# Interleaving of the two matmul layers in the tensor engine's schedule for the last MoE block (`d_pe`)

A Trainium2 kernel in raw Bass, reviewed for correctness before it was run.

## The reference

~~~python
import numpy as np
import jax
import jax.numpy as jnp
def _softmax(x, axis=-1):
    return jax.nn.softmax(x, axis=axis)
def _gelu(x):
    return jax.nn.gelu(x, approximate=True)
def _silu(x):
    return jax.nn.silu(x)
def _sigmoid(x):
    return jax.nn.sigmoid(x)
def _layernorm(x, axis=-1, eps=1e-05):
    m = jnp.mean(x, axis=axis, keepdims=True)
    v = jnp.var(x, axis=axis, keepdims=True)
    return (x - m) / jnp.sqrt(v + eps)
def _scatter_add(tgt, idx, src, axis=0):
    return tgt.at[idx].add(src)
def _segment_sum(src, seg, n):
    return jax.ops.segment_sum(src, seg, n)
kernel_name = 'mk_xattn_ffn_d2_seqx_r4_552c55'
def setup_inputs(seed: int=0):
    np.random.seed(seed)
    _w = jnp.asarray
    def _rec_inputs():
        import jax
        import jax.numpy as jnp
        _rk = jax.random.key(seed)
        x = -0.0003929 + 0.9999 * jax.random.normal(jax.random.fold_in(_rk, 1), (4, 512, 256), jnp.float32)
        _lenS = 512 - jax.random.randint(jax.random.fold_in(_rk, 7), (4,), 0, max(1, 512 // 4) + 1, jnp.int32)
        _lenS2 = 1601 - jax.random.randint(jax.random.fold_in(_rk, 8), (4,), 0, max(1, 1601 // 4) + 1, jnp.int32)
        _ctx_1024P = jax.random.normal(jax.random.fold_in(_rk, 11), (4, 16, 256), jnp.float32)
        _ctx_1024c = jax.random.dirichlet(jax.random.fold_in(_rk, 511), 0.3 * jnp.ones((16,), jnp.float32), (4, 1601))
        _ctx_1024t = jnp.einsum('bsk,bkd->bsd', _ctx_1024c, _ctx_1024P)
        _ctx_1024t = _ctx_1024t * jax.lax.rsqrt(jnp.mean(jnp.square(_ctx_1024t)) + 1e-12) * 0.953939
        ctx_1024 = 2.81802e-05 + 1.00001 * (_ctx_1024t + 0.3 * jax.random.normal(jax.random.fold_in(_rk, 611), (4, 1601, 256), jnp.float32))
        _validS = jnp.arange(512)[None, :] < _lenS[:, None]
        _validS2 = jnp.arange(1601)[None, :] < _lenS2[:, None]
        _causal = jnp.tril(jnp.ones((512, 512), dtype=bool))
        mask_BxSxS2_bk1 = jnp.broadcast_to(_validS2[:, None, :], (4, 512, 1601))
        return (x, ctx_1024, mask_BxSxS2_bk1)
    x, ctx_1024, mask_BxSxS2_bk1 = _rec_inputs()
    def _L0_xattn_setup():
        import jax, jax.numpy as jnp
        import numpy as np
        B, S, H = (8, 512, 256)
        key = jax.random.key(seed)
        ks = jax.random.split(key, 12)
        s = 1.0 / np.sqrt(H)
        return {'_q': jax.random.normal(ks[0], (B, S, H), jnp.float32), '_kv': jax.random.normal(ks[1], (B, S, H), jnp.float32), 'W_kv': jax.random.normal(ks[2], (H, 2 * H), jnp.float32) * s, 'b_kv': jnp.zeros((2 * H,), jnp.float32), 'W_q': jax.random.normal(ks[3], (H, H), jnp.float32) * s, 'b_q': jnp.zeros((H,), jnp.float32), 'W1': jax.random.normal(ks[4], (H, 4 * H), jnp.float32) * s, 'b1': jnp.zeros((4 * H,), jnp.float32), 'W2': jax.random.normal(ks[5], (4 * H, H), jnp.float32) * (1.0 / np.sqrt(4 * H)), 'b2': jnp.zeros((H,), jnp.float32)}
    _L0_xattn_all = _L0_xattn_setup()
    _L0_xattn_in = {k: v for k, v in _L0_xattn_all.items() if k in ('W_kv', 'b_kv', 'W_q', 'b_q', 'W1', 'b1', 'W2', 'b2')}
    del _L0_xattn_all
    def _L0_ffn_setup():
        import jax, jax.numpy as jnp
        import numpy as np
        B, S, D = (2, 256, 256)
        E, K, I = (8, 2, 256)
        LIMIT = 7.0
        ALPHA = 1.702
        def _swiglu(t, limit):
            glu = jnp.minimum(t[..., ::2], limit)
            lin = jnp.clip(t[..., 1::2], -limit, limit)
            return glu * jax.nn.sigmoid(ALPHA * glu) * (lin + 1.0)
        key = jax.random.key(seed)
        k0, k1, k2, k3 = jax.random.split(key, 4)
        return {'x': jax.random.normal(k0, (B, S, D), jnp.float32), 'norm_w': jnp.ones((D,), jnp.float32), 'gate_w': jax.random.normal(k1, (E, D), jnp.float32) / np.sqrt(D).astype(np.float32), 'gate_b': jnp.zeros((E,), jnp.float32), 'mlp1_w': jax.random.normal(k2, (E, 2 * I, D), jnp.float32) / np.sqrt(D).astype(np.float32), 'mlp1_b': jnp.zeros((E, 2 * I), jnp.float32), 'mlp2_w': jax.random.normal(k3, (E, D, I), jnp.float32) / np.sqrt(I).astype(np.float32), 'mlp2_b': jnp.zeros((E, D), jnp.float32)}
    _L0_ffn_all = _L0_ffn_setup()
    _L0_ffn_in = {k: v for k, v in _L0_ffn_all.items() if k in ('norm_w', 'gate_w', 'gate_b', 'mlp1_w', 'mlp1_b', 'mlp2_w', 'mlp2_b')}
    del _L0_ffn_all
    def _L1_xattn_setup():
        import jax, jax.numpy as jnp
        import numpy as np
        DIM = 256
        HEADS = 16
        DIM_HEAD = 64
        INNER = HEADS * DIM_HEAD
        B, N = (2, 512)
        key = jax.random.key(seed)
        ks = jax.random.split(key, 8)
        q = jax.random.normal(ks[0], (B, N, DIM), dtype=jnp.float32)
        k = jax.random.normal(ks[1], (B, N, DIM), dtype=jnp.float32)
        v = jax.random.normal(ks[2], (B, N, DIM), dtype=jnp.float32)
        causal = jnp.triu(jnp.ones((N, N), dtype=jnp.bool_), k=1)
        mask = jnp.broadcast_to(causal, (B, N, N))
        s = 0.02
        Wq = jax.random.normal(ks[3], (DIM, INNER), dtype=jnp.float32) * s
        Wk = jax.random.normal(ks[4], (DIM, INNER), dtype=jnp.float32) * s
        Wv = jax.random.normal(ks[5], (DIM, INNER), dtype=jnp.float32) * s
        Wo = jax.random.normal(ks[6], (INNER, DIM), dtype=jnp.float32) * s
        bo = jnp.zeros((DIM,), dtype=jnp.float32)
        return {'q': q, 'k': k, 'v': v, 'mask': mask, 'Wq': Wq, 'Wk': Wk, 'Wv': Wv, 'Wo': Wo, 'bo': bo}
    _L1_xattn_all = _L1_xattn_setup()
    _L1_xattn_in = {k: v for k, v in _L1_xattn_all.items() if k in ('Wq', 'Wk', 'Wv', 'Wo', 'bo')}
    del _L1_xattn_all
    def _L1_ffn_setup():
        import jax, jax.numpy as jnp
        import numpy as np
        B, S, D = (4, 128, 256)
        E, K, H = (64, 8, 64)
        ES, HS = (2, 512)
        key = jax.random.key(seed)
        ks = jax.random.split(key, 8)
        scale = 0.02
        rn = lambda k, shape, s: jax.random.normal(k, shape, jnp.float32) * s
        return {'x': rn(ks[0], (B, S, D), 1.0), 'router_w': rn(ks[1], (D, E), scale), 'router_b': jnp.zeros((E,), jnp.float32), 'w1': rn(ks[2], (E, D, H), scale), 'b1': jnp.zeros((E, H), jnp.float32), 'w2': rn(ks[3], (E, H, D), scale), 'b2': jnp.zeros((E, D), jnp.float32), 'sw1': rn(ks[4], (ES, D, HS), scale), 'sb1': jnp.zeros((ES, HS), jnp.float32), 'sw2': rn(ks[5], (ES, HS, D), scale), 'sb2': jnp.zeros((ES, D), jnp.float32)}
    _L1_ffn_all = _L1_ffn_setup()
    _L1_ffn_in = {k: v for k, v in _L1_ffn_all.items() if k in ('router_w', 'router_b', 'w1', 'b1', 'w2', 'b2', 'sw1', 'sb1', 'sw2', 'sb2')}
    del _L1_ffn_all
    return {'x': x, 'ctx_1024': ctx_1024, 'mask_BxSxS2_bk1': mask_BxSxS2_bk1, 'L0_xattn_W_kv': _L0_xattn_in['W_kv'], 'L0_xattn_b_kv': _L0_xattn_in['b_kv'], 'L0_xattn_W_q': _L0_xattn_in['W_q'], 'L0_xattn_b_q': _L0_xattn_in['b_q'], 'L0_xattn_W1': _L0_xattn_in['W1'], 'L0_xattn_b1': _L0_xattn_in['b1'], 'L0_xattn_W2': _L0_xattn_in['W2'], 'L0_xattn_b2': _L0_xattn_in['b2'], 'L0_ffn_norm_w': _L0_ffn_in['norm_w'], 'L0_ffn_gate_w': _L0_ffn_in['gate_w'], 'L0_ffn_gate_b': _L0_ffn_in['gate_b'], 'L0_ffn_mlp1_w': _L0_ffn_in['mlp1_w'], 'L0_ffn_mlp1_b': _L0_ffn_in['mlp1_b'], 'L0_ffn_mlp2_w': _L0_ffn_in['mlp2_w'], 'L0_ffn_mlp2_b': _L0_ffn_in['mlp2_b'], 'L1_xattn_Wq': _L1_xattn_in['Wq'], 'L1_xattn_Wk': _L1_xattn_in['Wk'], 'L1_xattn_Wv': _L1_xattn_in['Wv'], 'L1_xattn_Wo': _L1_xattn_in['Wo'], 'L1_xattn_bo': _L1_xattn_in['bo'], 'L1_ffn_router_w': _L1_ffn_in['router_w'], 'L1_ffn_router_b': _L1_ffn_in['router_b'], 'L1_ffn_w1': _L1_ffn_in['w1'], 'L1_ffn_b1': _L1_ffn_in['b1'], 'L1_ffn_w2': _L1_ffn_in['w2'], 'L1_ffn_b2': _L1_ffn_in['b2'], 'L1_ffn_sw1': _L1_ffn_in['sw1'], 'L1_ffn_sb1': _L1_ffn_in['sb1'], 'L1_ffn_sw2': _L1_ffn_in['sw2'], 'L1_ffn_sb2': _L1_ffn_in['sb2']}
def reference(x, ctx_1024, mask_BxSxS2_bk1, L0_xattn_W_kv, L0_xattn_b_kv, L0_xattn_W_q, L0_xattn_b_q, L0_xattn_W1, L0_xattn_b1, L0_xattn_W2, L0_xattn_b2, L0_ffn_norm_w, L0_ffn_gate_w, L0_ffn_gate_b, L0_ffn_mlp1_w, L0_ffn_mlp1_b, L0_ffn_mlp2_w, L0_ffn_mlp2_b, L1_xattn_Wq, L1_xattn_Wk, L1_xattn_Wv, L1_xattn_Wo, L1_xattn_bo, L1_ffn_router_w, L1_ffn_router_b, L1_ffn_w1, L1_ffn_b1, L1_ffn_w2, L1_ffn_b2, L1_ffn_sw1, L1_ffn_sb1, L1_ffn_sw2, L1_ffn_sb2):
    import jax
    import jax.numpy as jnp
    def _L0_xattn_ref(_q, _kv, W_kv, b_kv, W_q, b_q, W1, b1, W2, b2):
        import jax, jax.numpy as jnp
        import numpy as np
        B, S, H = (8, 512, 256)
        kv = _kv @ W_kv + b_kv
        k, v = jnp.split(kv, 2, axis=-1)
        q = _q @ W_q + b_q
        scores = jnp.einsum('bqh,bkh->bqk', q, k)
        attn = jax.nn.softmax(scores, axis=-1)
        out = jnp.einsum('bqk,bkh->bqh', attn, v)
        hidden = jax.nn.gelu(out @ W1 + b1, approximate=False)
        return hidden @ W2 + b2
    def _L0_ffn_ref(x, norm_w, gate_w, gate_b, mlp1_w, mlp1_b, mlp2_w, mlp2_b):
        import jax, jax.numpy as jnp
        import numpy as np
        B, S, D = (2, 256, 256)
        E, K, I = (8, 2, 256)
        LIMIT = 7.0
        ALPHA = 1.702
        def _swiglu(t, limit):
            glu = jnp.minimum(t[..., ::2], limit)
            lin = jnp.clip(t[..., 1::2], -limit, limit)
            return glu * jax.nn.sigmoid(ALPHA * glu) * (lin + 1.0)
        eps = jnp.finfo(x.dtype).eps
        h = x * jax.lax.rsqrt(jnp.mean(x * x, axis=-1, keepdims=True) + eps) * norm_w
        flat = h.reshape(-1, D)
        logits = flat @ gate_w.T + gate_b
        vals, idx = jax.lax.top_k(logits, K)
        wts = jax.nn.softmax(vals, axis=-1)
        t1 = jnp.einsum('td,efd->tef', flat, mlp1_w) + mlp1_b
        act = _swiglu(t1, LIMIT)
        y = jnp.einsum('tei,edi->ted', act, mlp2_w) + mlp2_b
        sel = jnp.take_along_axis(y, idx[:, :, None], axis=1)
        out = jnp.sum(sel * wts[:, :, None], axis=1).reshape(x.shape)
        return x + out
    def _L1_xattn_ref(q, k, v, mask, Wq, Wk, Wv, Wo, bo):
        import jax, jax.numpy as jnp
        import numpy as np
        DIM = 256
        HEADS = 16
        DIM_HEAD = 64
        INNER = HEADS * DIM_HEAD
        B, N = (2, 512)
        h, d = (HEADS, DIM_HEAD)
        scale = d ** (-0.5)
        b, n, _ = q.shape
        def heads_split(x):
            return x.reshape(b, -1, h, d).transpose(0, 2, 1, 3)
        qh = heads_split(q @ Wq)
        kh = heads_split(k @ Wk)
        vh = heads_split(v @ Wv)
        dots = jnp.einsum('bhid,bhjd->bhij', qh, kh) * scale
        mask_value = -jnp.finfo(dots.dtype).max
        dots = jnp.where(mask[:, None, :, :], mask_value, dots)
        attn = jax.nn.softmax(dots, axis=-1)
        out = jnp.einsum('bhij,bhjd->bhid', attn, vh)
        out = out.transpose(0, 2, 1, 3).reshape(b, n, h * d)
        out = out @ Wo + bo
        return out
    def _L1_ffn_ref(x, router_w, router_b, w1, b1, w2, b2, sw1, sb1, sw2, sb2):
        import jax, jax.numpy as jnp
        import numpy as np
        B, S, D = (4, 128, 256)
        E, K, H = (64, 8, 64)
        ES, HS = (2, 512)
        b_, s_, d_ = x.shape
        xf = x.reshape(-1, d_)
        probs = jax.nn.softmax(xf @ router_w + router_b, axis=-1)
        tw, ti = jax.lax.top_k(probs, K)
        tw = tw / jnp.sum(tw, axis=-1, keepdims=True)
        def body(acc, p):
            W1, B1, W2, B2, e = p
            h = jax.nn.silu(xf @ W1 + B1) @ W2 + B2
            cw = jnp.sum(jnp.where(ti == e, tw, 0.0), axis=-1)
            return (acc + cw[:, None] * h, None)
        routed, _ = jax.lax.scan(body, jnp.zeros_like(xf), (w1, b1, w2, b2, jnp.arange(w1.shape[0])))
        def shared_mlp(W1, B1, W2, B2):
            return jax.nn.silu(xf @ W1 + B1) @ W2 + B2
        shared = jnp.sum(jax.vmap(shared_mlp)(sw1, sb1, sw2, sb2), axis=0)
        return (routed + shared).reshape(b_, s_, d_)
    x = x + _L0_xattn_ref(_layernorm(x, axis=-1), ctx_1024, L0_xattn_W_kv, L0_xattn_b_kv, L0_xattn_W_q, L0_xattn_b_q, L0_xattn_W1, L0_xattn_b1, L0_xattn_W2, L0_xattn_b2)
    x = x + _L0_ffn_ref(_layernorm(x, axis=-1), L0_ffn_norm_w, L0_ffn_gate_w, L0_ffn_gate_b, L0_ffn_mlp1_w, L0_ffn_mlp1_b, L0_ffn_mlp2_w, L0_ffn_mlp2_b)
    x = x + _L1_xattn_ref(_layernorm(x, axis=-1), ctx_1024, ctx_1024, mask_BxSxS2_bk1, L1_xattn_Wq, L1_xattn_Wk, L1_xattn_Wv, L1_xattn_Wo, L1_xattn_bo)
    x = x + _L1_ffn_ref(_layernorm(x, axis=-1), L1_ffn_router_w, L1_ffn_router_b, L1_ffn_w1, L1_ffn_b1, L1_ffn_w2, L1_ffn_b2, L1_ffn_sw1, L1_ffn_sb1, L1_ffn_sw2, L1_ffn_sb2)
    return x
_drawn_inputs = setup_inputs
def setup_inputs(seed=0):
    import zlib
    import numpy as np
    out = dict(_drawn_inputs(seed))
    spreads = {'L0_xattn_b_kv': (0.0, 0.1),
     'L0_xattn_b_q': (0.0, 0.1),
     'L0_xattn_b1': (0.0, 0.1),
     'L0_xattn_b2': (0.0, 0.1),
     'L0_ffn_norm_w': (1.0, 0.2),
     'L0_ffn_gate_b': (0.0, 0.1),
     'L0_ffn_mlp1_b': (0.0, 0.1),
     'L0_ffn_mlp2_b': (0.0, 0.1),
     'L1_xattn_bo': (0.0, 0.1),
     'L1_ffn_router_b': (0.0, 0.8),
     'L1_ffn_b1': (0.0, 0.8),
     'L1_ffn_b2': (0.0, 0.554),
     'L1_ffn_sb1': (0.0, 0.602),
     'L1_ffn_sb2': (0.0, 0.1)}
    factors = {'L1_xattn_Wq': 8.0,
     'L1_xattn_Wk': 8.0,
     'L1_ffn_router_w': 4.165,
     'L1_ffn_w1': 8.0,
     'L1_ffn_w2': 8.0}
    for name, (base, spread) in spreads.items():
        noise = np.random.default_rng([zlib.crc32(name.encode()), seed]).standard_normal(out[name].shape)
        drawn = base * np.exp(spread * noise) if base else spread * noise
        out[name] = jnp.asarray(drawn.astype(out[name].dtype))
    for name, factor in factors.items():
        out[name] = (out[name] * factor).astype(out[name].dtype)
    return out
~~~

## The kernel before

This version passed the check below.

Parts that the change does not touch are left out, as marked.

~~~python
from contextlib import ExitStack
import concourse.bass as bass
from concourse import mybir
F32 = mybir.dt.float32
BF16 = mybir.dt.bfloat16
F32R = mybir.dt.float32r
U8 = mybir.dt.uint8
I32 = mybir.dt.int32
U32 = mybir.dt.uint32
ACT = mybir.ActivationFunctionType
ALU = mybir.AluOpType
AX = mybir.AxisListType
P = 128
B, S, D = 4, 512, 256
S2 = 1601
KD = D // P
QT = S // P
NT = B * QT
S2P = S2 + 1
KT = -(-S2 // P)
KLAST = S2 - (KT - 1) * P
E0, I0 = 8, 256
GR = 2
GT = NT // GR
NB = (GT * P * 2 + E0 * (P - 1)) // P
NCH = -(-NB // 4)
OWN = 14
TABLES = 3 + 8
E1, H1 = 64, 64
ES, HS = 2, 512
TOP1 = 8
G1 = E1 * H1 // 512
GS = ES * HS // 512
HEADS, DH = 16, 64
PAIRS = HEADS // 2
WIN = S2 // 4
W0 = S2 - WIN
LN_EPS = 1e-5
RMS_EPS = 1.1920928955078125e-07
BIG = 3.4028234663852886e38
LIMIT, ALPHA = 7.0, 1.702
MASKED = 3.0e38
SKEW = 80
COLS = {}
ROWS = {}
# ... lines 46 to 51 left out
NCOLS = _place(COLS, [("bq", KD), ("bk", KD), ("bv", KD), ("b1", 8), ("mlp1_b", 4 * E0), ("l1_b1", 4 * (G1 + GS)),
                      ("gate_b", 1), ("router_b", 1)])
NROWS = _place(ROWS, [("b2", D), ("norm_w", D), ("bo", D)])
def split_matmul(pe, out, w, x, first=True, last=True):
    pe.matmul(out, w[0], x[0], start=first, stop=False)
    pe.matmul(out, w[0], x[1], start=False, stop=False)
    return pe.matmul(out, w[1], x[0], start=False, stop=last)
def build_program(nc, x, ctxT, ctx, mask, cols, rows, l0_wqT, l0_wkT, l0_wv, l0_w1, l0_w2, gate_wT,
                  mlp1, mlp2, mlp1_bT, mlp2_b, l1_wp, router_w, l1_w1, l1_w2, l1_b2, out):
    with ExitStack() as ctx_all:
        def sem(name):
            return ctx_all.enter_context(nc.semaphore(name))
        def keep(name, shape, dt=F32):
            return ctx_all.enter_context(nc.sbuf_tensor(name, shape, dt))
        def arena():
            stack = ExitStack()
            def sb(name, shape, dt=F32):
                return stack.enter_context(nc.sbuf_tensor(name, shape, dt))
            return stack, sb
        X = keep("X", [P, NT, D])
        ident = keep("ident", [P, P])
        halfneg = keep("halfneg", [P, NT])
        C = keep("C", [P, NCOLS])
        R = keep("R", [P, NROWS])
        stT, sb = arena()
        ZT = sb("ZT", [P, B, 2, KD, S], F32R)
# ... lines 78 to 83 left out
        Z = keep("Z", [P, QT, D])
# ... lines 85 to 96 left out
        PS = ctx_all.enter_context(nc.psum_tensor("PS", [P, 8, 512], F32))
        zs = [nc.dram_tensor(f"zs{g}", [NB * P, D], F32).ap() for g in range(GR)]
        ys = [nc.dram_tensor(f"ys{g}", [NB * P, D], F32).ap() for g in range(GR)]
        wscratch = nc.dram_tensor("wscratch", [G1 * 8, B * S], F32).ap()
# ... lines 101 to 159 left out
        with ExitStack() as first_use:
            a_raw = first_use.enter_context(nc.sbuf_tensor("a_raw", [P, 3, KD, D], F32))
# ... lines 162 to 222 left out
        PG = 4
        KW = WIN // 4
# ... lines 225 to 233 left out
        with ExitStack() as first_use:
            e_b2 = [first_use.enter_context(nc.sbuf_tensor("e_b2", [P, E0, D], F32)), e_b2late]
# ... lines 236 to 271 left out
        LN = {k: sem("ln_" + k) for k in ("moments", "ve", "rstd", "z", "turned", "hi", "lo", "shift", "h",
# ... lines 273 to 276 left out
        def wait_past(eng, s, value):
            if isinstance(value, int) and value <= 0:
                return
            eng.wait_ge(s, value)
        def each(eng, n, steps, peel=True):
            if peel:
                steps(0)
# ... lines 284 to 290 left out
        def ln_moments(dve, s, batches):
            L = LN
# ... lines 293 to 319 left out
        def ln_scale(dve, s, b, tiles=range(QT)):
            dve.wait_ge(LN["rstd"], s * B + b + 1)
            wait_past(dve, LN["turned"], (s * B + b) * 2)
            for i in tiles:
                n = b * QT + i
                dve.tensor_scalar(Z[:, i, :], X[:, n, :], mv[:, n, 0:1], rs[:, n:n + 1], ALU.subtract, ALU.mult
                                  ).then_inc(LN["z"], 1)
        def ln_turn(pe, s, b, j, bank, rms=False, freed=2):
            q = (s * B + b) * 2 + j
            pe.wait_ge(LN["h" if rms else "z"], (b if rms else s * B + b) * QT + 2 * j + 2)
# ... lines 330 to 371 left out
        A = {k: sem("a_" + k) for k in (
# ... lines 373 to 375 left out
        TG = [(0, 4), (4, 4), (8, 4), (12, 1)]
        DENSE_AT = [2 * QT + 1, 3 * QT + 2]
        B2_AT = [2 * QT + 2, 3 * QT + 1]
        TB = [(4, 0), (5, 0), (0, 0), (7, KD * P)]
# ... lines 380 to 382 left out
        CW = (S2 - 1) // 4
# ... lines 384 to 786 left out
        SPLIT_AT = 1
# ... lines 788 to 793 left out
        def split_pool(pool, F, mem):
            def split(g, wpar):
                pool.wait_ge(F["w_in"], g * 32 + 32)
                wait_past(pool, F["y"], (g - 1) * B)
                pool.tensor_copy(mem["w2"][wpar][0][:, :, :], mem["w2r"][:, :, :]).then_inc(F["w2_hi"], 1)
            return split
        def split_dve(dve, F, mem):
            def split(g, wpar):
# ... lines 802 to 805 left out
                dve.tensor_tensor(mem["w2"][wpar][1][:, :, :], mem["w2r"][:, :, :],
                                  mem["w2"][wpar][0][:, :, :].bitcast(F32), ALU.subtract).then_inc(F["w_lo"], 1)
            return split
        def dense_high(act, g):
# ... lines 810 to 815 left out
            act.activation(memM["w1"][g][0][:, :, :], memM["w1r"][:, :, :], ACT.Copy).then_inc(M["w1_hi"], 1)
            act.activation(memM["w2"][g][0][:, :, :], memM["w2r"][:, :, :], ACT.Copy).then_inc(M["w2_hi"], 1)
        def dense_low(dve, g):
            dve.wait_ge(M["w1_hi"], g + 1)
# ... lines 820 to 822 left out
            dve.tensor_tensor(memM["w2"][g][1][:, :, :], memM["w2r"][:, :, :], memM["w2"][g][0][:, :, :].bitcast(F32),
                              ALU.subtract).then_inc(M["w_lo"], 1)
        def load_weights(sp, F, mem, w1, w2, g):
            sp.dma_start(mem["w1r"][:, :, :], w1[g].rearrange("(k p) n -> p k n", p=P)).then_inc(F["w_in"], 16)
            sp.dma_start(mem["w2r"][:, :, :], w2[g].rearrange("(k p) n -> p k n", p=P)).then_inc(F["w_in"], 16)
        def high_hidden(eng, F, mem, u, b, m, KTH, ready, source_unit=None):
            eng.wait_ge(ready, (u if source_unit is None else source_unit) * KTH + m + 1)
# ... lines 830 to 835 left out
        def low_hidden(eng, F, mem, u, b, m, KTH):
            eng.wait_ge(F["h_hi"], u * KTH + m + 1)
            eng.tensor_tensor(mem["h"][b % 2][1][:, m, :], mem["hf"][:, m, :],
                              mem["h"][b % 2][0][:, m, :].bitcast(F32), ALU.subtract).then_inc(F["h_lo"], 1)
        M = ffn_sems("m", "act")
        bias_added = sem("m_bias_added")
        MU = 2 * B
        BR = {k: sem("br_" + k) for k in ("w_in", "w_hi", "w_lo", "lt", "lt_out", "lg", "own", "sig", "wt",
                                          "wt_out", "pre", "z_first")}
        SP_ = {k: sem("e_" + k) for k in ("w_in", "counted", "planned", "moved0", "moved1", "z_in0", "z_in1",
                                          "b_in", "pre", "t", "zt", "h", "swiglu", "sig", "ht", "ht_out", "y", "y_out",
                                          "stored0", "stored1", "stored2", "stored3")}
        NY = 4
        PL = 16
        PLAN = [g * PL for g in range(GR)]
# ... lines 851 to 867 left out
        CF = CG = attn_sems("_")
        PF = {k: sem("p_" + k) for k in ("ctx_in", "hi", "lo", "mask_in")}
        EARLY = [("wv", 0, 15), ("ctx", 0, 16), ("qk", 0, 17), ("wo", 0, 18), ("ctx", 1, 19), ("qk", 1, 20),
# ... lines 871 to 981 left out
        def m_gelu(act, v, ms=range(4)):
            for m in ms:
                act.wait_ge(M["h"], v * 4 + m + 1)
                wait_past(act, M["h_lo"], (v - 1) * 4 + m + 1)
                act.activation(memM["hf"][:, m, :], PS[:, m, :], ACT.Gelu, bias=col("b1", v % 2 * 4 + m)
                               ).then_inc(M["act"], 1)
        def gathered(b):
            return (GR * 2 * GT if b % 2 == 0 else 0) * 16 + (b // 2 + 1) * 8 * 16
        def combine(dve, b, of=range(2 * QT)):
            rows_of = e_rows(b)
            for j in of:
# ... lines 993 to 996 left out
                if j == QT:
                    dve.wait_ge(x_done[1], b * 8 + QT)
                t = b * QT + i
                dve.scalar_tensor_tensor(X[:, t, :], rows_of[:, k, i, :], e_wk[:, t, k:k + 1], X[:, t, :],
                                         ALU.mult, ALU.add).then_inc(x_done[1], 1)
            if of[-1] == 2 * QT - 1:
                dve.wait_ge(x_done[1], (b + 1) * 8)
        def gather(pool, b):
            stored_until(pool, (b // 2 + 1) * NB)
            if b == 3:
                pool.wait_ge(x_done[1], 3 * 8)
            rows_of = e_rows(b)
            for k in range(2):
# ... lines 1010 to 1017 left out
        def mb_pe(pe):
            def m_second(v, tick):
                b, g = v // 2, v % 2
                pe.wait_ge(M["h_lo"], v * 4 + 4)
                wait_past(pe, x_done[0], b * 2)
                pe.wait_ge(A["o_lo"], B * KD)
                for i in range(QT):
# ... lines 1025 to 1037 left out
            def logits(b):
                pe.wait_ge(LN["lo"], (B + b) * 2 + 2)
                pe.wait_ge(BR["w_lo"], 1)
                for k in range(KD):
                    last = split_matmul(pe, PS[0:E0, 7, :], [w[:, k, :] for w in b_gate],
                                        [ZT[:, b, h, k, :] for h in range(2)], k == 0, k == KD - 1)
                last.then_inc(BR["lt"], 1)
# ... lines 1045 to 1049 left out
            def count(g):
                pe.wait_ge(constants, TABLES)
                pe.wait_ge(SP_["planned"], PLAN[g] + 3)
                pe.matmul(PS[0:E0, 7, 0:1], e_c[:, 3, 3 + GT, :], e_ones[:, 0:1], start=True, stop=True)
                ranks = PS[:, 7, 64:64 + GT * E0]
                pe.matmul(ranks, e_tri[:, :], e_c[:, 0, 4:4 + GT, :].rearrange("p t e -> p (t e)"), start=True, stop=False,
                          skip_group_check=True)
                last = pe.matmul(ranks, e_ones[:, :], e_c[:, 3, 3:3 + GT, :].rearrange("p t e -> p (t e)"), start=False,
                                 stop=False, skip_group_check=True)
                last.then_inc(SP_["counted"], 1)
            def places(g):
                pe.wait_ge(SP_["planned"], PLAN[g] + 7)
                pe.matmul(PS[:, 7, 64:64 + GT * E0].rearrange("p (t e) -> p t e", e=E0), e_nbB[:, :],
                          e_tri[0:E0, 0:E0].unsqueeze(1).to_broadcast([E0, GT, E0]), start=False, stop=True,
                          skip_group_check=True)
                pe.matmul(PS[0:E0, 7, 1:2], e_tri[0:E0, 0:E0], e_nb[:, :], start=True, stop=True
                          ).then_inc(SP_["counted"], 1)
            def blocks_table(g):
                pe.wait_ge(SP_["planned"], PLAN[g] + 15)
                last = pe.matmul(PS[0:1, 7, 128:128 + NB], e_col[:, :], e_hot[:, g, :], start=True, stop=True)
                last.then_inc(SP_["counted"], 1)
            def m_tick(t):
                if t == 8:
                    pe.wait_ge(flag_sum, 7)
                    pe.matmul(PS[0:1, 6, 0:1], fl_b[:, 0:1], fl_b[:, 1:2], start=True, stop=True).then_inc(flag_sum, 1)
                for b in range(2):
                    at = t - 16 * b
# ... lines 1077 to 1110 left out
            def first(q):
# ... lines 1112 to 1120 left out
                for k in range(KD):
                    last = pe.matmul(PS[:, 2 + q % 2, :], e_zt[q % 3][:, k, :], w[:, 0, k, :], start=False,
                                     stop=k == KD - 1, skip_group_check=True)
                last.then_inc(SP_["h"], 1)
            def turned_back(q):
# ... lines 1126 to 1129 left out
                last.then_inc(SP_["ht"], 1)
            def second(q):
                w = e_w2[:, bass.ds(expert[q], 1), :, :]
                pe.wait_ge(SP_["ht_out"], q + 1)
                pe.wait_ge(BR["pre"], q + 1)
                for k in range(KD):
                    last = pe.matmul(PS[:, 4 + q % 2, 0:D], e_ht[q % 2][:, k, :], w[:, 0, k, :], start=False,
                                     stop=k == KD - 1, skip_group_check=True)
                last.then_inc(SP_["y"], 1)
            def tick(q):
# ... lines 1140 to 1170 left out
            for q in range(GR * NB):
# ... lines 1172 to 1175 left out
                if q + 1 < GR * NB:
                    turned_back(q + 1)
                second(q)
                tick(q)
        def mb_act(act):
# ... lines 1181 to 1189 left out
            def z_add(b, tiles=range(QT)):
                act.wait_ge(LN["shift"], b + 1)
                for i in tiles:
                    xt = X[:, b * QT + i, :]
                    one = act.activation(xt, xt, ACT.Identity, scale=e_ac[:, b, 0, i:i + 1], bias=e_ac[:, b, 1, i:i + 1])
                    if i == QT - 1:
                        one.then_inc(LN["zadd"], 1)
            def high(b):
                for j in range(2):
# ... lines 1199 to 1225 left out
            def prefill_output(q):
# ... lines 1227 to 1231 left out
                if q < 2:
                    act.wait_ge(x_done[0], 2 * B)
                else:
                    act.wait_ge(SP_["y_out"], q - 1)
# ... lines 1236 to 1314 left out
        def mb_pool(pool):
            ALL = [(k, i) for i in range(GT) for k in range(2)]
# ... lines 1317 to 1348 left out
        def mb_dve(dve):
            def m_add(b):
                dve.wait_ge(M["y"], 2 * b + 2)
                dve.wait_ge(bias_added, B)
                for h in range(2):
                    xs = X[:, b * QT + 2 * h:b * QT + 2 * h + 2, :]
                    dve.tensor_tensor(xs, PS[:, 4 + h, :].rearrange("p (t d) -> p t d", t=2), xs,
                                      ALU.add).then_inc(x_done[0], 1)
                dve.wait_ge(x_done[0], 2 * b + 2)
            def low(v, ms=range(4)):
                for m in ms:
# ... lines 1360 to 1580 left out
        DM = ffn_sems("d", "act", "mul", "wb_in0", "wb_in1")
        attn_done = sem("attn_done")
        DR = {k: BR[k] for k in ("w_in", "w_hi", "w_lo", "lt", "lt_out", "lg", "wt", "wt_out")}
        DR |= {k: sem("dr_" + k) for k in ("one", "max", "exp", "own", "sel", "w", "stored0", "stored1")}
        GD = GS + G1
        DU = GD * B
        def d_first_sync(sp):
            sp.dma_start(memD["w1r"][:, :, :], l1_w1[0].rearrange("(k p) n -> p k n", p=P)).then_inc(DM["w_in"], 16)
            sp.dma_start(memD["w2r"][:, :, :], l1_w2[0].rearrange("(k p) n -> p k n", p=P)).then_inc(DM["w_in"], 16)
        def d_first_pool(pool):
            pool.wait_ge(DM["w_in"], 32)
            pool.tensor_copy(memD["w1"][0][0][:, :, :], memD["w1r"][:, :, :]).then_inc(DM["w1_hi"], 1)
            pool.tensor_copy(memD["w2"][0][0][:, :, :], memD["w2r"][:, :, :]).then_inc(DM["w2_hi"], 1)
        def d_first_low(dve, layer):
            dve.wait_ge(DM[f"w{layer}_hi"], 1)
            dve.tensor_tensor(memD[f"w{layer}"][0][1][:, :, :], memD[f"w{layer}r"][:, :, :],
                              memD[f"w{layer}"][0][0][:, :, :].bitcast(F32), ALU.subtract).then_inc(DM["w_lo"], 1)
        def d_hidden(pe, u, ms=range(4)):
            g, b = u // B, u % B
            if b == 0:
                pe.wait_ge(DM["w_lo"], g * 2 + 1 if u == 0 else g * 2 + 2)
            if g == 0:
                pe.wait_ge(LN["lo"], (3 * B + b) * 2 + 2)
            for m in ms:
                wait_past(pe, DM["act"], (u - 1) * 4 + m + 1)
                for k in range(KD):
                    last = split_matmul(pe, PS[:, m, :], [w[:, k, m * P:(m + 1) * P] for w in memD["w1"][g % 2]],
                                        [ZT[:, b, h, k, :] for h in range(2)], k == 0, k == KD - 1)
                last.then_inc(DM["h"], 1)
        def d_silu(act, u, ms=range(4)):
            b1 = COLS["l1_b1"][0] + u // B * 4
            for m in ms:
                act.wait_ge(DM["h"], u * 4 + m + 1)
                wait_past(act, DM["h_lo"], (u - 1) * 4 + m + 1)
                act.activation(memD["hf"][:, m, :], PS[:, m, :], ACT.Silu,
                               bias=C[:, b1 + m:b1 + m + 1]).then_inc(DM["act"], 1)
        def d_sync(sp):
            sp.dma_start(d_rw_raw[:, :, :], router_w.rearrange("(k p) e -> p k e", p=P)).then_inc(DR["w_in"], 16)
            sp.dma_start(d_b2[:, :], l1_b2).then_inc(DR["w_in"], 16)
            def weights(g):
                sp.wait_ge(DM["w_lo"], g * 2)
                sp.dma_start(memD["w1r"][:, :, :], l1_w1[g].rearrange("(k p) n -> p k n", p=P)).then_inc(DM["w_in"], 16)
                sp.dma_start(memD["w2r"][:, :, :], l1_w2[g].rearrange("(k p) n -> p k n", p=P)).then_inc(DM["w_in"], 16)
            def by_token(g, b, r):
                wait_past(sp, DM["mul"], (r - 1) * 4)
                for s in range(2):
                    src = wscratch[(g - GS) * 8:(g - GS) * 8 + 8, b * S:(b + 1) * S].rearrange("(m s) t -> s m t", s=2)[s]
                    sp.dma_start(d_wb[b % 2][s * H1:(s + 1) * H1, :, :],
                                 src.unsqueeze(0).to_broadcast([H1, 4, S])).then_inc(DM[f"wb_in{b % 2}"], 16)
            weights(1)
            weights(2)
            for b in range(B):
                sp.wait_ge(DR["wt_out"], b + 1)
                sp.dma_start(wscratch[0:E1, b * S:(b + 1) * S], d_wT[b][0:E1, :]).then_inc(DR[f"stored{b % 2}"], 16)
                if b == 1:
                    weights(GS + 1)
                sp.wait_ge(DR[f"stored{b % 2}"], 16 * (b // 2 + 1))
                by_token(GS, b, b)
            for g in range(GS + 1, GD):
                if g + 1 < GD:
                    weights(g + 1)
                for b in range(B):
                    by_token(g, b, (g - GS) * B + b)
        def d_turned(b):
            return PS[:, 7, b % 2 * QT * E1:(b % 2 + 1) * QT * E1]
        def d_pe(pe):
            def second(u):
                g, b = u // B, u % B
                pe.wait_ge(DM["h_lo"], u * 4 + 4)
                if u == 0:
                    pe.wait_ge(DM["w_lo"], 2)
                    pe.wait_ge(attn_done, 1)
                wait_past(pe, x_done[3], u * 2)
                if g == GD - 1:
                    pe.wait_ge(DR["one"], B)
                    pe.wait_ge(DR["wt_out"], b + 1)
                    pe.wait_ge(DR["w_in"], 64)
                for i in range(QT):
                    o = PS[:, 4 + i // 2, (i % 2) * D:(i % 2 + 1) * D]
                    for k in range(4):
                        last = split_matmul(pe, o, [h[:, k, i * P:(i + 1) * P] for h in memD["h"][b % 2]],
                                            [w[:, k, :] for w in memD["w2"][g % 2]], k == 0, k == 3 and g < GD - 1)
                    if g == GD - 1:
                        last = pe.matmul(o, d_wT[b][:, i * P:(i + 1) * P], d_b2[:, :], start=False, stop=True)
                last.then_inc(DM["y"], 1)
            def logits(b):
                if b == 0:
                    pe.wait_ge(LN["lo"], 2 * B * 4)
                    pe.wait_ge(DR["w_lo"], 2)
                    pe.wait_ge(DR["w_in"], 64)
                else:
                    pe.wait_ge(DR["lt_out"], B + b)
                for k in range(KD):
                    last = split_matmul(pe, PS[0:E1, 6, :], [w[:, k, :] for w in d_rw],
                                        [ZT[:, b, h, k, :] for h in range(2)], k == 0, k == KD - 1)
                last.then_inc(DR["lt"], 1)
            def turn_logits(b):
                pe.wait_ge(DR["lt_out"], B + b + 1)
                wait_past(pe, DR["exp"], b * QT)
                for i in range(QT):
                    last = pe.transpose(d_turned(b)[:, i * E1:(i + 1) * E1], d_lt[b % 2][:, i * P:(i + 1) * P],
                                        ident[0:E1, 0:E1])
                last.then_inc(DR["lg"], 1)
            def turn_weights(b):
                pe.wait_ge(DR["w"], b * QT + QT)
                pe.wait_ge(DR["lt_out"], 2 * B)
                wait_past(pe, DR["wt_out"], b)
                for i in range(QT):
                    last = pe.transpose(PS[0:E1, 6, i * P:(i + 1) * P], d_w[:, b % 2, i, :], ident[:, :])
                last.then_inc(DR["wt"], 1)
            for u in range(DU):
                if u + 1 < DU:
                    d_hidden(pe, u + 1)
                second(u)
                if u == 0:
                    for j in range(2):
                        ln_turn(pe, 3, B - 1, j, 6 + j)
                if 2 <= u < 2 + B:
                    turn_logits(u - 2)
                if 1 <= u < 1 + B:
                    logits(u - 1)
                if 5 <= u < 5 + B:
                    turn_weights(u - 5)
        def d_act(act):
            split = split_act(act, DM, memD)
            def logits_out(b):
                act.wait_ge(DR["lt"], B + b + 1)
                if b >= 2:
                    act.wait_ge(DR["lg"], B + b - 1)
                act.activation(d_lt[b % 2][:, :], PS[0:E1, 6, :], ACT.Identity,
                               bias=col("router_b", 0)[0:E1]).then_inc(DR["lt_out"], 1)
            def exponentials(b):
                act.wait_ge(DR["max"], b + 1)
                for i in range(QT):
                    n = b * QT + i
                    act.activation(d_pr[:, n, :], d_turned(b)[:, i * E1:(i + 1) * E1], ACT.Exp,
                                   bias=d_nm[:, n:n + 1], accum_out=d_sm[:, n:n + 1]).then_inc(DR["exp"], 1)
            def weights_out(b):
                act.wait_ge(DR["wt"], b + 1)
                act.activation(d_wT[b][0:E1, :], PS[0:E1, 6, :], ACT.Copy).then_inc(DR["wt_out"], 1)
            for u in range(DU):
                g, b = u // B, u % B
                d_silu(act, u, range(2, 4) if u == 0 else range(4))
                if u == 0:
                    act.wait_ge(DR["w_in"], 64)
                    act.activation(d_rw[0][:, :, :], d_rw_raw[:, :, :], ACT.Copy).then_inc(DR["w_hi"], 1)
                if u == 1:
                    for j in range(2):
                        ln_high(act, 3, B - 1, j, 6 + j)
                if 2 <= u < 2 + B:
                    logits_out(u - 2)
                if 3 <= u < 3 + B:
                    exponentials(u - 3)
                if 6 <= u < 6 + B:
                    weights_out(u - 6)
                if b == 1 and g + 1 < GD:
                    split(g + 1, (g + 1) % 2)
        def d_pool(pool):
            split = split_pool(pool, DM, memD)
            for u in range(DU):
                g, b = u // B, u % B
                r = u - GS * B
                for m in range(4):
                    if g < GS:
                        high_hidden(pool, DM, memD, u, b, m, 4, DM["act"], u)
                    else:
                        high_hidden(pool, DM, memD, u, b, m, 4, DM["mul"], r)
                if u == 0:
                    ln_rstd(pool, 3, [B - 1])
                if b == 1 and g + 1 < GD:
                    split(g + 1, (g + 1) % 2)
        def d_dve(dve):
            split = split_dve(dve, DM, memD)
            def greatest(b):
                dve.wait_ge(DR["lg"], B + b + 1)
                dve.tensor_reduce(d_nm[:, b * QT:(b + 1) * QT], d_turned(b).rearrange("p (i e) -> p i e", e=E1),
                                  AX.X, ALU.max, negate=True).then_inc(DR["max"], 1)
            def weights(b):
                ts = slice(b * QT, (b + 1) * QT)
# ... lines 1760 to 1785 left out
            def add_second(u):
                b = u % B
                dve.wait_ge(DM["y"], u + 1)
                for h in range(2):
                    xs = X[:, b * QT + 2 * h:b * QT + 2 * h + 2, :]
                    dve.tensor_tensor(xs, PS[:, 4 + h, :].rearrange("p (t d) -> p t d", t=2), xs,
                                      ALU.add).then_inc(x_done[3], 1)
            for u in range(DU):
                g, b = u // B, u % B
                r = u - GS * B
                if g >= GS:
                    dve.wait_ge(DM[f"wb_in{b % 2}"], (r // 2 + 1) * 32)
                    for m in range(4):
                        dve.wait_ge(DM["act"], u * 4 + m + 1)
                        dve.tensor_tensor(memD["hf"][:, m, :], memD["hf"][:, m, :], d_wb[b % 2][:, m, :],
                                          ALU.mult).then_inc(DM["mul"], 1)
                for m in range(4):
                    low_hidden(dve, DM, memD, u, b, m, 4)
                if u > 0:
                    add_second(u - 1)
# ... lines 1806 to 1814 left out
                if u == 2:
                    for b_one in range(B):
                        dve.memset(d_wT[b_one][E1:E1 + ES, :], 1.0).then_inc(DR["one"], 1)
                if 3 <= u < 3 + B:
                    greatest(u - 3)
                if 4 <= u < 4 + B:
                    weights(u - 4)
                if b == 1 and g + 1 < GD:
                    split(g + 1, (g + 1) % 2)
            add_second(DU - 1)
        bo_added = sem("c_bo_added")
        def add_bo(pool, b):
# ... lines 1827 to 1829 left out
        WQ, WK, WV, WO = 0, KD, 2 * KD, 3 * KD
# ... lines 1831 to 1835 left out
        def v_groups(m):
            return tile_groups(m)
        def c_sync(sp, m, F, fast=False):
            if fast:
                for b in range(B):
# ... lines 1841 to 1870 left out
        def c_pe(pe, m, F, fast=False):
            nb = m["sbufs"]
            TB = 2 if fast else 6
# ... lines 1874 to 1881 left out
            def unit(it, b):
# ... lines 1883 to 1887 left out
                for k in range(KD):
                    last = split_matmul(pe, PS[:, 4, :], [w[:, WQ + k, :] for w in m["w"]], [z[:, 0, k, :] for z in zb],
                                        k == 0, k == KD - 1)
                last.then_inc(F["q"], 1)
                nch = len(chunks(m))
                for n, (c0, cw) in enumerate(chunks(m)):
                    if n:
                        pe.wait_ge(F["k_lo"], it * nch + n)
                    for k in range(KD):
                        last = split_matmul(pe, PS[:, 5, 0:cw], [w[:, WK + k, :] for w in m["w"]],
                                            [c[:, k, c0:c0 + cw] for c in cc], k == 0, k == KD - 1)
                    last.then_inc(F["k"], 1)
                if not fast:
                    wait_past(pe, F["t_out_dve"], it * 8 * ngr)
                for n, (t0, nt) in enumerate(v_groups(m)):
                    if n:
                        pe.wait_ge(F["v_out"], it * len(v_groups(m)) + n)
                    for t in range(t0, t0 + nt):
                        k0, kw = m["kt"][t]
                        for k in range(KD):
                            last = split_matmul(pe, PS[0:kw, 6, (t - t0) * P:(t - t0 + 1) * P],
                                                [c[:, k, k0:k0 + kw] for c in cc], [w[:, WV + k, :] for w in m["w"]],
                                                k == 0, k == KD - 1)
                    last.then_inc(F["v"], 1)
                def scores(n):
# ... lines 1913 to 1920 left out
                    for c0, cw in chunks(m):
                        o = PS[:, n % 2, 0:cw] if fast else sall[:, c0:c0 + cw]
                        last = split_matmul(pe, o, [q[h * DH:(h + 1) * DH, i * P:(i + 1) * P] for q in m["q"]],
                                            [k[h * DH:(h + 1) * DH, c0:c0 + cw] for k in m["k"]])
                    last.then_inc(F["s"], 1)
# ... lines 1926 to 1939 left out
                def attend(heads):
# ... lines 1941 to 1947 left out
                    for t, (k0, kw) in enumerate(m["kt"]):
                        for h in heads:
                            last = pe.matmul(PS[h * DH:(h + 1) * DH, 7, :], m["v"][0:kw, t, h * DH:(h + 1) * DH],
                                             m["pt"][0:kw, h if fast else 0, t, :], start=t == 0,
                                             stop=t == len(m["kt"]) - 1, skip_group_check=True)
                    last.then_inc(F["u"], 1)
                if fast:
# ... lines 1955 to 1969 left out
                for i in range(QT):
                    wo = [w[:, WO:WO + 2, :].rearrange("p a n -> p (a n)") for w in m["w"]]
                    last = split_matmul(pe, PS[:, 4 + i // 2, (i % 2) * D:(i % 2 + 1) * D],
                                        [u[:, i * P:(i + 1) * P] for u in m["u"]], wo)
                last.then_inc(F["y"], 1)
            over_units(pe, fast, start, unit)
        def c_act(act, m, F, fast=False):
            if fast:
                for b in range(B):
# ... lines 1979 to 2025 left out
            over_units(act, fast, start, unit)
        def c_pool(pool, m, F, fast=False):
            if not fast:
                pool.memset(g_c[0][:, :, S2:S2P].bitcast(F32), 0.0).then_inc(F["pad"], 1)
# ... lines 2030 to 2041 left out
            over_units(pool, fast, lambda pair: None, unit)
        def c_dve(dve, m, F, fast=False):
            if fast:
                for b in range(B):
# ... lines 2046 to 2131 left out
            over_units(dve, fast, start, unit)
            dve.tensor_copy(flag[1:2, 0:1], flag[0:1, 0:1]) if False else None
            dve.wait_ge(F["x"], PAIRS * B * 2)
            dve.memset(fl_s[:, 0:1], 0.0).then_inc(attn_done, 1)
        UNITS = PAIRS * B
        PHASES = UNITS // PG
        BS, BT, BU, BK, BY = 0, 2, 4, 5, 6
        SPLITS = {}
# ... lines 2140 to 2166 left out
        NORM_AT = [(2, 2, 2), (2, 3, 5)] + [(3, b, PG * (B + b + 1) + 1) for b in range(B - 1)]
        def turned_in(u):
            return [(st_, b, j) for st_, b, um in NORM_AT for j in range(2) if um + 2 + j == u]
        def w_sync(sp, F):
# ... lines 2171 to 2178 left out
            context(2)
            sp.wait_ge(x_done[1], B * 8)
            for k in range(KD):
                sp.dma_start(c_wv_raw[:, k, :].rearrange("p (a n) -> p a n", a=PG),
# ... lines 2183 to 2207 left out
        def w_pe(pe, F):
            def keys(u):
# ... lines 2210 to 2219 left out
                for k in range(KD):
                    last = split_matmul(pe, PS[:, BK, 0:WIN], [w[:, KD + k, :] for w in c_qk[p]],
                                        [c[:, k, :] for c in c_c[ph % 2]], k == 0, k == KD - 1)
                last.then_inc(F["k"], 1)
            def queries(u):
# ... lines 2225 to 2228 left out
                for k in range(KD):
                    last = split_matmul(pe, PS[:, BU, :], [w[:, k, :] for w in c_qk[p]],
                                        [ZT[:, b, h, k, :] for h in range(2)], k == 0, k == KD - 1)
                last.then_inc(F["q"], 1)
            def values(n, k_done):
# ... lines 2234 to 2241 left out
                for k in range(KD):
                    last = split_matmul(pe, PS[0:KW, values_bank(n), :], [c[:, k, t * KW:(t + 1) * KW] for c in c_c[ph % 2]],
                                        [w[:, k, :] for w in c_wv], k == 0, k == KD - 1)
                last.then_inc(F["v"], 1)
# ... lines 2246 to 2272 left out
            def attend(u, half):
# ... lines 2274 to 2278 left out
                for t in (2 * half, 2 * half + 1):
                    for h in range(2):
                        last = pe.matmul(PS[h * DH:(h + 1) * DH, BU, :],
                                         c_v[ph % 2][0:KW, t, p * P + h * DH:p * P + (h + 1) * DH],
                                         c_pt[u % 2][0:KW, h, t, :], start=t == 0, stop=t == 3, skip_group_check=True)
                if half == 1:
                    last.then_inc(F["u"], 1)
            def project(u):
# ... lines 2287 to 2291 left out
                for i in range(QT):
                    o = PS[:, BY + i // 2, (i % 2) * D:(i % 2 + 1) * D]
                    for n, (a, c) in enumerate([(0, 0), (0, 1), (1, 0)]):
                        last = pe.matmul(o, c_u[a][:, i * P:(i + 1) * P], c_wo[p][c][:, :],
                                         start=p == 0 and i % 2 == 0 and n == 0, stop=p == PG - 1 and n == 2,
                                         skip_group_check=True)
                last.then_inc(F["y"], 1)
            values(0, 0)
# ... lines 2300 to 2448 left out
        def w_dve(dve, F):
# ... lines 2450 to 2563 left out
            dve.wait_ge(F["x"], PHASES * 2)
            dve.memset(fl_s[:, 0:1], 0.0).then_inc(attn_done, 1)
        def g_sync(sp, m, F):
            sp.wait_ge(PF["lo"], len(EARLY))
            sp.wait_ge(PF["mask_in"], 32)
            sp.wait_ge(x_done[1], B * 8)
            c_sync(sp, m, F)
            sp.wait_ge(attn_done, 1)
            d_first_sync(sp)
        def g_pe(pe, m, F):
            for j in range(2):
                ln_turn(pe, 2, 1, j, 6 + j)
            pe.wait_ge(x_done[1], B * 8)
            ln_pe(pe, 2, batches=range(2, B))
            wait_blocks(pe, 2)
            c_pe(pe, m, F)
            pe.wait_ge(attn_done, 1)
            ln_pe(pe, 3, batches=range(B - 1))
            d_hidden(pe, 0)
        def g_act(act, m, F):
# ... lines 2584 to 2587 left out
            c_act(act, m, F)
            act.wait_ge(attn_done, 1)
            ln_act(act, 3, batches=range(B - 1))
            d_silu(act, 0, range(2))
        def g_dve(dve, m, F):
# ... lines 2593 to 2598 left out
            c_dve(dve, m, F)
            dve.wait_ge(attn_done, 1)
            ln_dve(dve, 3, batches=range(B - 1))
            for layer in (1, 2):
                d_first_low(dve, layer)
        def g_pool(pool, m, F):
# ... lines 2605 to 2611 left out
            c_pool(pool, m, F)
            pool.wait_ge(attn_done, 1)
            ln_rstd(pool, 3, range(B - 1))
            d_first_pool(pool)
# ... lines 2616 to 2624 left out
        def _(sp):
# ... lines 2626 to 2628 left out
            both_paths(sp, w_sync, g_sync)
            sp.wait_ge(attn_done, 1)
            d_sync(sp)
            for b in range(B):
                sp.wait_ge(x_done[3], ((GD - 1) * B + b + 1) * 2)
                sp.dma_start(out[b].rearrange("(i p) d -> p i d", p=P), X[:, b * QT:(b + 1) * QT, :]).then_inc(x_in[b], 16)
            for b in range(B):
# ... lines 2636 to 2668 left out
def kernel(**inp):
# ... lines 2670 to 2706 left out
    args = {k: nc.dram_tensor(k, v.shape, mybir.dt.from_np(v.dtype), kind="ExternalInput").ap()
            for k, v in arrays.items()}
    args["out"] = nc.dram_tensor("out", (B, S, D), F32, kind="ExternalOutput").ap()
# ... lines 2710 to 2713 left out
~~~

## The change

The last block runs each unit's first-layer matmuls (`d_hidden`, four column blocks into PSUM banks 0 to 3) one unit ahead of the second-layer matmuls (`second`, four token tiles into banks 4 and 5). The change alternates the two, one block of the next unit's hidden layer and then one token tile of the current unit's output, so that the activation engine receives hidden blocks at an even pace. The wait on the residual add is also split by bank, so that bank 4 can be refilled as soon as its own half has been added.

~~~diff
--- before.py
+++ after.py
@@ -1643,27 +1643,29 @@
                     by_token(g, b, (g - GS) * B + b)
         def d_turned(b):
             return PS[:, 7, b % 2 * QT * E1:(b % 2 + 1) * QT * E1]
         def d_pe(pe):
-            def second(u):
+            def second(u, i):
                 g, b = u // B, u % B
-                pe.wait_ge(DM["h_lo"], u * 4 + 4)
-                if u == 0:
-                    pe.wait_ge(DM["w_lo"], 2)
-                    pe.wait_ge(attn_done, 1)
-                wait_past(pe, x_done[3], u * 2)
+                if i == 0:
+                    pe.wait_ge(DM["h_lo"], u * 4 + 4)
+                    if u == 0:
+                        pe.wait_ge(DM["w_lo"], 2)
+                        pe.wait_ge(attn_done, 1)
+                    if g == GD - 1:
+                        pe.wait_ge(DR["one"], B)
+                        pe.wait_ge(DR["wt_out"], b + 1)
+                        pe.wait_ge(DR["w_in"], 64)
+                if i % 2 == 0:
+                    wait_past(pe, x_done[3], (u - 1) * 2 + i // 2 + 1)
+                o = PS[:, 4 + i // 2, (i % 2) * D:(i % 2 + 1) * D]
+                for k in range(4):
+                    last = split_matmul(pe, o, [h[:, k, i * P:(i + 1) * P] for h in memD["h"][b % 2]],
+                                        [w[:, k, :] for w in memD["w2"][g % 2]], k == 0, k == 3 and g < GD - 1)
                 if g == GD - 1:
-                    pe.wait_ge(DR["one"], B)
-                    pe.wait_ge(DR["wt_out"], b + 1)
-                    pe.wait_ge(DR["w_in"], 64)
-                for i in range(QT):
-                    o = PS[:, 4 + i // 2, (i % 2) * D:(i % 2 + 1) * D]
-                    for k in range(4):
-                        last = split_matmul(pe, o, [h[:, k, i * P:(i + 1) * P] for h in memD["h"][b % 2]],
-                                            [w[:, k, :] for w in memD["w2"][g % 2]], k == 0, k == 3 and g < GD - 1)
-                    if g == GD - 1:
-                        last = pe.matmul(o, d_wT[b][:, i * P:(i + 1) * P], d_b2[:, :], start=False, stop=True)
-                last.then_inc(DM["y"], 1)
+                    last = pe.matmul(o, d_wT[b][:, i * P:(i + 1) * P], d_b2[:, :], start=False, stop=True)
+                if i == QT - 1:
+                    last.then_inc(DM["y"], 1)
             def logits(b):
                 if b == 0:
                     pe.wait_ge(LN["lo"], 2 * B * 4)
                     pe.wait_ge(DR["w_lo"], 2)
@@ -1689,10 +1691,13 @@
                     last = pe.transpose(PS[0:E1, 6, i * P:(i + 1) * P], d_w[:, b % 2, i, :], ident[:, :])
                 last.then_inc(DR["wt"], 1)
             for u in range(DU):
                 if u + 1 < DU:
-                    d_hidden(pe, u + 1)
-                second(u)
+                    d_hidden(pe, u + 1, [0])
+                for i in range(QT):
+                    second(u, i)
+                    if i + 1 < QT and u + 1 < DU:
+                        d_hidden(pe, u + 1, [i + 1])
                 if u == 0:
                     for j in range(2):
                         ln_turn(pe, 3, B - 1, j, 6 + j)
                 if 2 <= u < 2 + B:
~~~

## The check

The check is the build for the chip, then a run in the instruction-level simulator with its race detector on. The run must end, and the outputs must be finite and agree with the reference within bounds. The ways it can end:

A. it passes
B. a data race: two accesses to the same memory (SBUF, PSUM or DRAM) that nothing orders, a PSUM bank conflict among them
C. a semaphore race: a wait that different increments can meet, or an increment or clear that is not ordered with a wait and can change what the wait sees
D. deadlock or hang: instructions wait on each other for ever, whether the build finds the cycle, the simulator stops, or the run times out
E. NaN or inf turns up in an output or on the way
F. wrong values: finite, but they differ from the reference by more than the check allows
G. a read of memory that was never written or still holds another tile's data, or an access out of bounds
H. the build refuses the kernel: no space, an operand or instruction that the hardware rules do not allow, or a check of the builder such as low-precision accumulation
I. the chip stops the program with an error

## The review, before the run

**Sizes.** GS = 2, G1 = 8, GD = 10, B = 4, so DU = 40. The PE order for trip u is now hidden(u+1,0), second(u,0), hidden(u+1,1), second(u,1), hidden(u+1,2), second(u,2), hidden(u+1,3), second(u,3). QT and the number of hidden blocks are both 4, so every block is issued once. On u = 39 the `u + 1 < DU` guards drop the hidden part.

**Banks 4 and 5 (largest change).** DVE reads them in `add_second(u-1)`: h=0 on bank 4, then h=1 on bank 5, each with `.then_inc(x_done[3], 1)`. After h=0 of unit u-1 the count is 2(u-1)+1, and after h=1 it is 2(u-1)+2.
- PE waits `(u - 1) * 2 + i // 2 + 1`. That is 2(u-1)+1 at i=0 before bank 4, and 2(u-1)+2 at i=2 before bank 5.
- Tiles 1 and 3 fall in the bank their predecessor waited for.
- At u=0 the values are -1 and 0, which `wait_past` skips.
- While DVE still reads bank 5, PE's `second` and `d_hidden` write only bank 4 and banks 0 to 3. The Trainium skill's PSUM page ties collisions to the same bank and quadrant, so this overlap is legal.
- All increments of `x_done[3]` shown come from DVE in order, so an odd threshold has one meaning.

**`y`.** It is incremented once per unit, at `i == QT - 1`, on the last PE matmul. `add_second` waits u+1, and `split_pool` waits `(g - 1) * B`. Both still mean that all four tiles are complete.

**Accumulation groups.** The switch between layers happens only after a whole group is closed: hidden stops at k == KD-1, and `second` stops at k == 3 or with the bias matmul in the last group. Tile 1's start in bank 4 clears written-bits but not data, as the skill's PSUM page says. Tile 0 is already closed by then, exactly as before.

**Banks 0 to 3.** Each `d_hidden` call keeps `wait_past(pe, DM["act"], (u - 1) * 4 + m + 1)` and one `h` increment per m, so the counts are unchanged. The repeated `w_lo` and `LN["lo"]` waits are harmless.

**Deadlock.** hidden(u+1,1..3) now sits behind second(u,0..2), so those waits must not need it.
- `h_lo` ≥ 4u+4 needs hidden(u), not hidden(u+1). Its last block is issued before second(u-1,3).
- `x_done[3]` needs DVE trip u: `low_hidden(u)`, then `add_second(u-1)`, which needs y ≥ u from PE trip u-1.
- DVE trip u+1 needs all of hidden(u+1), which precedes second(u,3), and it asks for y(u) only after that.
- `greatest(u-3)` needs `turn_logits` of PE trip u-1. `logits_out(u-2)` needs `logits` of trip u-1. Neither moved past its consumer.
- At u=0, second(0,0) needs h_lo 4, w_lo 2 and attn_done, none of which depends on hidden(1,1..3).
- In group 9 the waits on `one`, `wt_out` and `w_in` are met long before u = 36.

**`h[b % 2]` reuse.** Part of `high_hidden` is not shown, so its explicit guard against second(u-2) cannot be read. Even without one, `act` for (u,m) implies hidden(u,m). hidden(u,0) still follows second(u-2,3) in PE order, as in the old schedule.

**Weights.** w2[g%2] is overwritten for g+2 only after y ≥ (g+1)B. w1[g%2] is overwritten on ACT after `d_silu` of unit (g+1)B+1, which implies every hidden block of group g has finished.

**Banks 6 and 7.** `ln_turn`, `logits`, `turn_logits` and `turn_weights` still follow the whole of `second(u)`, with the same waits.

**Numerics, shapes, initial writes.** Operands, dtypes and the order within each sum are identical. `last` is always bound before use. The `DR` waits run at i == 0, ahead of the first bias matmul.

The place that deserves least trust is the split `x_done[3]` wait, because it releases bank 4 earlier than before. The counts above close it.

Chances: A 93%, B 2%, C 1%, D 2%, E 0.3%, F 1%, G 0.3%, H 0.3%, I 0.1%.

Forecast: A

## The result

The version passed the check. It also gave the right result on a Trainium2 chip.

## Why

**Refilling banks 4 and 5.** DVE reads these banks in `add_second`, bank 4 at h=0 and bank 5 at h=1. Each read ends in `.then_inc(x_done[3], 1)`, so after unit u-1 the count is 2(u-1)+1 and then 2(u-1)+2.

PE waits on `wait_past(pe, x_done[3], (u - 1) * 2 + i // 2 + 1)` at i=0 and i=2, which asks for exactly those two values. At u=0 they are -1 and 0, and `wait_past` returns at once.

No other wait shown in `d_pe` covers this. `h_lo` reaches 4u+4 in `low_hidden(u)`, which stands before `add_second(u-1)` in the DVE loop. A threshold without the `+ 1` would be met one increment early; for bank 4 at unit u the add of unit u-2 would already meet it. PE could then write bank 4 while DVE still reads it (not run).

**PE in bank 4 while DVE reads bank 5.** This overlap is new. The Trainium skill's page on PSUM ties a collision to one bank and quadrant, and these are two banks. Tiles 0 and 1 use only bank 4, tiles 2 and 3 only bank 5, and `d_hidden` uses banks 0 to 3.

**Accumulation groups.** The two layers alternate only between whole groups. `d_hidden` ends each block with `k == KD - 1`. `second` ends each tile with `k == 3 and g < GD - 1`, or with the bias matmul carrying `stop=True`. Tile 0 is therefore closed when tile 1 starts in the same bank. Alternating the k steps of tiles 0 and 1 would let one start clear the other's written-bits and lose a partial sum (not run).

**The `y` count.** `if i == QT - 1: last.then_inc(DM["y"], 1)` gives one increment per unit, on its last matmul. `add_second` waits for `u + 1`, so it reads only after all four tiles. An increment on every tile would release DVE too early (not run).

**Progress.** On trip u PE runs hidden(u+1,0), second(u,0), hidden(u+1,1), second(u,1), hidden(u+1,2), second(u,2), hidden(u+1,3), second(u,3).
- second(u,0) waits for `h_lo` of 4u+4. That needs hidden(u,0..3), all issued before second(u-1,3).
- It also waits for the first half of `add_second(u-1)`, which needs `y` of u, given at the end of trip u-1.
- hidden(u+1,m) waits for `act` of 4u+m+1. ACT gives it in `d_silu(u)`, which waits for `h_lo` of 4(u-1)+m+1, already needed by second(u-1,0).

None of these waits needs a PE instruction placed behind it. If hidden(u+1,3) came after second(u+1,0), then second(u+1,0) would be the waiter in front. It would wait for an `h_lo` count that needs the block behind it, and PE would stop (not run).

**Reuse of `h`.** Unit u writes the buffer that second(u-2) read. The high part follows `act` or `mul`, so it follows hidden(u,m), which stands after second(u-2,3) in PE order. The low part is on DVE, after `add_second(u-2)` has waited for `y` of u-1.

**Numerics.** Operands and the order within each sum are unchanged, as the passing comparison fits.

**Not settled.** No run with a wait weakened is shown, so the need for each wait rests on the code alone. Parts of `high_hidden` and the weight splits are left out, and they may hold further waits. No timing is shown, so any gain in speed is open.

## On a chip

A simulator pass leaves open whether the real PE and DVE, at their own timing, can work in banks 4 and 5 side by side; by the bank rule above they may. Here the chip run also gave the right result, so nothing went wrong in that run, though the result does not show whether the two accesses overlapped in time. No chip timing is shown.

## The review in hindsight

The forecast was right. The deciding step was the count on the split wait: "That is 2(u-1)+1 at i=0 before bank 4, and 2(u-1)+2 at i=2 before bank 5", set against the two DVE increments in their code order. It also gave the trip u=0 its own line and noted that the remaining overlap is on different banks.

The deadlock walk placed each newly delayed hidden block against the waits now in front of it, which is the right test for a reordered queue. One link was not written out: hidden(u+1,m) waits for `act`, and `d_silu` in turn waits for `h_lo` of the unit before. That link closes, because second(u-1,0) already needs the same count, so the gap cost nothing.

## What to carry to other kernels

When two streams on one in-order engine are interleaved, list the new order for one trip and check that no wait depends on an instruction now placed behind it. When one wait is split into finer ones, match each new threshold to the increment that ends the read of that very bank, including the first trip. If accumulation groups share a PSUM bank and quadrant, check that no group's start falls while another group there is still open, and keep an increment that stands for a whole unit on that unit's last instruction.
